# A change to a kernel

A Trainium2 kernel in raw Bass. Each change is traced through the code before it is run; then its result is given, and at the end why.

## The inputs

From the reference program:

~~~python
kernel_name = 'mk_hybrid_d4_jaxref_r8_7088c0'
~~~

The reference program's inputs, by name, type and shape:

~~~text
L0_attn_a_x: float32 [4, 512, 128]
L0_attn_a_c_attn_w: float32 [384, 128]
L0_attn_a_c_attn_b: float32 [384]
L0_attn_a_q2l_w: float32 [32, 8]
L0_attn_a_q2l_b: float32 [32]
L0_attn_a_kv2l_w: float32 [32, 8]
L0_attn_a_kv2l_b: float32 [32]
L0_attn_a_l2o_w: float32 [8, 32]
L0_attn_a_l2o_b: float32 [8]
L0_attn_a_wqk_w: float32 [32, 32]
L0_attn_a_wqk_b: float32 [32]
L0_attn_a_cproj_w: float32 [128, 128]
L0_attn_a_cproj_b: float32 [128]
L0_attn_b_w_qkv: float32 [384, 128]
L0_attn_b_w_fc: float32 [128, 128]
L0_attn_b_b_fc: float32 [128]
L0_attn_b_gamma: float32 [128]
L0_attn_b_beta: float32 [128]
L0_ffn_Wg: float32 [128, 8]
L0_ffn_W1: float32 [8, 128, 176]
L0_ffn_W2: float32 [8, 128, 176]
L0_ffn_W3: float32 [8, 176, 128]
L0_ffn_Ws1: float32 [128, 352]
L0_ffn_Ws2: float32 [128, 352]
L0_ffn_Ws3: float32 [352, 128]
L1_attn_a_norm_w: float32 [128]
L1_attn_a_a: float32 [16, 64, 64]
L1_attn_a_b: float32 [16, 8, 64]
L1_attn_a_c: float32 [16, 64, 8]
L1_attn_a_skip: float32 [16, 8]
L1_attn_a_w_out: float32 [128, 128]
L1_attn_a_b_out: float32 [128]
L1_attn_b_Wqkv: float32 [384, 128]
L1_attn_b_bqkv: float32 [384]
L1_attn_b_Wproj: float32 [128, 128]
L1_attn_b_bproj: float32 [128]
L1_attn_b_scale: float32 []
L1_ffn_router_weight: float32 [16, 128]
L1_ffn_e_bias: float32 [16]
L1_ffn_gate_w: float32 [16, 64, 128]
L1_ffn_up_w: float32 [16, 64, 128]
L1_ffn_down_w: float32 [16, 128, 64]
L1_ffn_sh_gate_w: float32 [128, 128]
L1_ffn_sh_up_w: float32 [128, 128]
L1_ffn_sh_down_w: float32 [128, 128]
L2_attn_a_in_proj_w: float32 [512, 128]
L2_attn_a_conv_w: float32 [256, 4]
L2_attn_a_conv_b: float32 [256]
L2_attn_a_x_proj_w: float32 [96, 256]
L2_attn_a_dt_proj_w: float32 [256, 64]
L2_attn_a_dt_proj_b: float32 [256]
L2_attn_a_A_log: float32 [256, 16]
L2_attn_a_D: float32 [256]
L2_attn_a_out_proj_w: float32 [128, 256]
L2_attn_b_in_proj_w: float32 [512, 128]
L2_attn_b_conv_w: float32 [256, 4]
L2_attn_b_conv_b: float32 [256]
L2_attn_b_x1_proj_w: float32 [40, 256]
L2_attn_b_dt1_proj_w: float32 [256, 8]
L2_attn_b_dt1_proj_b: float32 [256]
L2_attn_b_A1_log: float32 [256, 16]
L2_attn_b_D1: float32 [256]
L2_attn_b_x2_proj_w: float32 [40, 256]
L2_attn_b_dt2_proj_w: float32 [256, 8]
L2_attn_b_dt2_proj_b: float32 [256]
L2_attn_b_A2_log: float32 [256, 16]
L2_attn_b_D2: float32 [256]
L2_attn_b_out_proj_w: float32 [128, 256]
L2_ffn_w1_w: float32 [512, 128]
L2_ffn_w1_s: float32 [512]
L2_ffn_w2_w: float32 [512, 128]
L2_ffn_w2_s: float32 [512]
L2_ffn_h1_w: float32 [512, 512]
L2_ffn_h1_s: float32 [512]
L2_ffn_h2_w: float32 [512, 512]
L2_ffn_h2_s: float32 [512]
L2_ffn_w3_w: float32 [128, 512]
L2_ffn_w3_s: float32 [128]
L3_attn_a_Wq: float32 [256, 128]
L3_attn_a_Wk: float32 [256, 128]
L3_attn_a_Wv: float32 [256, 128]
L3_attn_a_Wo: float32 [128, 256]
L3_attn_b_Wk: float32 [128, 128]
L3_attn_b_Wv: float32 [128, 128]
L3_attn_b_Wr: float32 [128, 128]
L3_attn_b_Wo: float32 [128, 128]
L3_attn_b_time_decay: float32 [128]
L3_attn_b_time_first: float32 [128]
L3_ffn_phi_w: float32 [2048, 128]
L3_ffn_phi_b: float32 [2048]
L3_ffn_expert_w: float32 [64, 128, 128]
L3_ffn_expert_b: float32 [64, 128]
~~~

## The kernel

This version passes the check below. Parts that the changes do not touch are left out, as marked.

~~~python
from contextlib import ExitStack, contextmanager
import numpy as np
import concourse.bass as bass
from concourse import mybir
F32 = mybir.dt.float32
BF16 = mybir.dt.bfloat16
F16 = mybir.dt.float16
U32 = mybir.dt.uint32
ALU = mybir.AluOpType
ACT = mybir.ActivationFunctionType
AX = mybir.AxisListType
P = 128
BATCH, TIME = 4, 512
TOKENS = BATCH * TIME
CHUNK = 512
CHUNKS = TOKENS // CHUNK
# ... lines 17 to 21 left out
class Core:
    def __init__(self, nc):
        self.nc = nc
        self.count = 0
        self.spent = []
        self.fetch = None
@contextmanager
def stage(g, semaphores):
# ... lines 30 to 32 left out
    with ExitStack() as ctx:
        def sb(name, shape, dtype=F32):
            return ctx.enter_context(nc.sbuf_tensor(f"{name}_{n}", shape, dtype))
        sems = [nc.alloc_semaphore(f"{name}_{n}") for name in semaphores.split()]
        if g.spent:
            nc.clear_and_free_semaphores(g.spent)
        yield sb, sems
        g.spent = sems
def warm(nc, g, home, count):
    for _ in range(count):
        nc.tensor.matmul(home, g.ident_bf, g.bf_small[:, 0:CHUNK], start=True, stop=True)
def chunk(tensor, b):
    return tensor[:, bass.ds(b * CHUNK, CHUNK)]
def fixed(tensor, j):
# ... lines 47 to 54 stand in the diff
        if self.arrived:
            pe.wait_ge(self.arrived[c], 16)
        nc.tensor.matmul(self.centre[c], g.centre, fixed(g.resid, c), start=True, stop=True).then_inc(self.centred, 1)
    def mean_chunk(self, pe, c):
        nc, g = self.g.nc, self.g
        pe.wait_ge(self.squared, c + 1)
        if c >= 2:
            pe.wait_ge(self.logged, c - 1)
        nc.tensor.matmul(self.var[c % 2], g.mean_of, self.sq[:, c, :], start=True, stop=True).then_inc(self.var_ready, 1)
    def tensor(self, pe, first=0, last=CHUNKS):
        for c in range(first, last):
            if c == first:
                self.centre_chunk(pe, c)
            if c + 1 < last:
                self.centre_chunk(pe, c + 1)
            self.mean_chunk(pe, c)
    def scalar(self, act, first=0, last=CHUNKS):
        nc, g = self.g.nc, self.g
        def square(c):
            act.wait_ge(self.centred, c + 1)
            nc.scalar.activation(self.sq[:, c, :], self.centre[c], ACT.Square).then_inc(self.squared, 1)
        def invert(c):
            act.wait_ge(self.var_ready, c + 1)
            nc.scalar.activation(self.rstd[:, c, :], self.var[c % 2], ACT.Ln, bias=g.eps5).then_inc(self.logged, 1)
            act.wait_ge(self.logged, c + 1)
            nc.scalar.activation(self.rstd[:, c, :], self.rstd[:, c, :], ACT.Exp, scale=-0.5).then_inc(self.rstd_ready, 1)
        if first == 0:
            nc.scalar.preload_act_table_set("natural_log_exp_and_others")
        for c in range(first, last):
            if c == first:
                square(c)
            if c + 1 < last:
                square(c + 1)
            invert(c)
# ... lines 89 to 95 stand in the diff
    ITEMS = STEP * QT
    TURNS = CHUNKS * GROUPS
    RING, VALUES, FIRST = 12, 3, 1
    SCALE = LAT ** -0.5
    PARTS_DMA = 12 * 16
    MAXIMA = slice(96, 96 + 2 * STEP)
    with stage(g, InnerNorm.SEMAPHORES + " table_cast qkv_ready qkv_kept lat_ready turned roped qk_ready x_kept q1_kept k1_kept rest_ready k2_kept q2_kept low_kept "
                  "vlat_ready vl_kept v2_ready v_kept stacked0 stacked1 cleared score_ready max_ready maxt_ready hi_kept m_placed "
                  "st_ready exp_ready weighed logged inv_ready y_kept out_ready resid_done biased bounced_k bounced_q rows_set "
                  "max_twice sums_kept den_ready choice_made trimmed") as (sb, sems):
        (qkv_ready, qkv_kept, lat_ready, turned, roped, qk_ready, x_kept, q1_kept, k1_kept, rest_ready, k2_kept, q2_kept, low_kept,
         vlat_ready, vl_kept, v2_ready, v_kept, stacked0, stacked1, cleared, score_ready, max_ready, maxt_ready, hi_kept, m_placed,
         st_ready, exp_ready, weighed, logged, inv_ready, y_kept, out_ready, resid_done, biased, bounced_k, bounced_q, rows_set,
         max_twice, sums_kept, den_ready, choice_made, trimmed) = sems[7:]
        table_cast = sems[6]
        stacked, bounced = (stacked0, stacked1), (bounced_k, bounced_q)
        spread = nc.dram_tensor("a_spread", (GROUPS, 2, 3, P, CHUNK), BF16).ap()
# ... lines 113 to 135 left out
        norm = InnerNorm(g, sems[:6], bank[2:6], bank[0:2], pt[:, 0:CHUNKS, :], pt[:, CHUNKS:2 * CHUNKS, :], g.x_loaded)
# ... lines 137 to 147 left out
        with nc.Block() as block:
            @block.tensor
            def _(pe):
# ... lines 151 to 160 left out
                def latents(i, m):
# ... lines 162 to 170 left out
                    else:
                        pe.wait_ge(turned, m * 4 + 1)
# ... lines 173 to 175 left out
                    elif i:
                        pe.wait_ge(turned, m * 4 + 2)
                    nc.tensor.matmul(high(m), w[src + "_s"][:, at], qkv[:, i, :], start=True, stop=True).then_inc(lat_ready, 1)
                def queries(m):
                    pe.wait_ge(turned, m * 4 + 4)
                    pe.wait_ge(roped, m * 2 + 1)
                    nc.tensor.matmul(high(m), w["wqk"], qr[:, :], start=True, stop=True).then_inc(qk_ready, 1)
                def value_latents(m):
                    c, grp = m // GROUPS, m % GROUPS
                    pe.wait_ge(qkv_kept, c * 3 + 3)
                    pe.wait_ge(turned, m * 4 + 3)
# ... lines 187 to 281 left out
                for i in range(TURNS * ITEMS + 3):
                    m, n = i // ITEMS, i % ITEMS
                    ahead, nxt = m + 2 < TURNS, m + 1 < TURNS
                    third, turn = m + 3 < TURNS, (m + 3) % GROUPS == 0
# ... lines 286 to 326 left out
            def _(act):
# ... lines 328 to 379 left out
                for i in range(TURNS * ITEMS):
# ... lines 381 to 385 left out
                    nc.scalar.activation(pt[:, i % RING, kt * P:CHUNK], bank[i % 2][:, kt * P:CHUNK], ACT.Exp,
                                         scale=SCALE).then_inc(exp_ready, 1)
# ... lines 388 to 449 left out
            def _(dve):
                def rope(i, m):
# ... lines 452 to 454 left out
                    nc.vector.scalar_tensor_tensor(out=rc[:, :], in0=low(m), scalar=w[bias], in1=w["cos"],
                                                   op0=ALU.add, op1=ALU.mult).then_inc(turned, 1)
                    dve.wait_ge(lat_ready, m * 4 + 2 * i + 2)
                    nc.vector.scalar_tensor_tensor(out=rs[:, :], in0=high(m), scalar=w[bias + "_s"], in1=w["sin"],
                                                   op0=ALU.add, op1=ALU.mult).then_inc(turned, 1)
                    dve.wait_ge(turned, m * 4 + 2 * i + 2)
# ... lines 461 to 466 left out
                def left(i, m):
# ... lines 468 to 470 left out
                    nc.vector.tensor_tensor(rest[:, i, :], (kr, x)[i][:, :], (kp, qp)[i][:, m % 2, 0, :], ALU.subtract).then_inc(rest_ready, 1)
                def third(i, m):
# ... lines 473 to 475 left out
                    nc.vector.tensor_tensor((kp, qp)[i][:, m % 2, 2, :], rest[:, i, :], (kp, qp)[i][:, m % 2, 1, :],
                                            ALU.subtract).then_inc(low_kept, 1)
# ... lines 478 to 495 left out
                def place_maxima(m):
                    dve.wait_ge(hi_kept, m + 1)
                    nc.vector.scalar_tensor_tensor(out=qs1[MAXIMA, m % GROUPS, :, :],
# ... lines 499 to 501 left out
                                                   op0=ALU.mult, op1=ALU.subtract).then_inc(m_placed, 1)
# ... lines 503 to 510 left out
                dve.wait_ge(g.loaded["l0a"], 16)
# ... lines 512 to 529 left out
                dve.wait_ge(g.loaded["c32"], 16)
# ... lines 531 to 535 left out
                for m in range(TURNS):
                    ahead, nxt = m + 2 < TURNS, m + 1 < TURNS
                    further, turn = m + 3 < TURNS, (m + 3) % GROUPS == 0
# ... lines 539 to 569 left out
def chosen(nc, link, sb, name, values, pick, width):
    top = sb(f"{name}_top", [P, TILES, 8])
# ... lines 572 to 580 left out
    return top, rest
def linked(dve, step, between):
    count = [0]
    def link(ins):
        count[0] += 1
        ins.then_inc(step, 1)
        between(count[0])
        dve.wait_ge(step, count[0])
    def skip():
        count[0] += 1
    return link, skip
class TopTwoRouter:
# ... lines 593 to 598 stand in the diff
    def scalar(self, nc, act, step):
        act.wait_ge(step, 5)
        nc.scalar.activation(self.e[:], self.e[:], ACT.Exp).then_inc(step, 1)
    def vector(self, nc, dve, step, sb, scores, weights, between):
        link, skip = linked(dve, step, between)
        top, picked = chosen(nc, link, sb, "r_e", scores[:], 2, 8)
        den = sb("r_den", [P, TILES])
        wide = [P, TILES, 8]
        link(nc.vector.tensor_tensor(self.e[:], scores[:], top[:, :, 0:1].broadcast_to(wide), ALU.subtract))
        dve.wait_ge(step, 6)
        skip()
        link(nc.vector.tensor_tensor(picked[:], picked[:], self.e[:], ALU.mult))
        link(nc.vector.tensor_reduce(den[:], picked[:], AX.X, ALU.add))
        link(nc.vector.reciprocal(den[:], den[:]))
        return nc.vector.tensor_tensor(weights, picked[:], den[:].unsqueeze(2).broadcast_to(wide), ALU.mult)
class GroupedRouter:
# ... lines 615 to 620 stand in the diff
        self.g = g
    def scalar(self, nc, act, step):
        pass
    def vector(self, nc, dve, step, sb, scores, weights, between):
        link, _ = linked(dve, step, between)
        wide = [P, TILES, 16]
        biased = sb("r_biased", wide)
# ... lines 628 to 652 left out
        link(nc.vector.tensor_reduce(total[:], weights, AX.X, ALU.add))
        link(nc.vector.tensor_scalar(total[:], total[:], self.TINY, None, ALU.add))
        link(nc.vector.reciprocal(total[:], total[:]))
        link(nc.vector.tensor_scalar(total[:], total[:], self.SCALE, None, ALU.mult))
        return tt(weights, weights, total[:].unsqueeze(2).broadcast_to(wide), ALU.mult)
def gated_experts(g, router):
    nc, bank, w = g.nc, g.bank, g.w[router.pack]
    experts, LAG = router.experts, router.LAG
    order = router.shared + router.routed
    SHARED, ROUTED, EACH = len(router.shared), len(router.routed), len(order)
# ... lines 663 to 668 stand in the diff
        return [(0, cut - m * P, m * P // router.width), (cut - m * P, P, cut // router.width)]
# ... lines 670 to 683 stand in the diff
        flat = sb("r_flat", [P, CHUNK])
        router.e = sb("r_exp", [P, TILES, 8])
        with nc.Block() as block:
            @block.tensor
            def _(pe):
                def gate_up(i):
                    c, m = i // EACH, order[i % EACH]
                    if i < 2:
                        pe.wait_ge(norm.normed, 2 * i + 2)
                    elif i == 2:
# ... lines 694 to 705 stand in the diff
                    if k == 0 and c < 2:
                        pe.wait_ge(norm.logged, CHUNKS)
                    elif k == 0:
                        pe.wait_ge(resid_done, c - 1)
                    if k < SHARED:
                        pe.wait_ge(product_done, i + 1)
                    else:
                        pe.wait_ge(weighed, routed_before(i) + 1)
                    nc.tensor.matmul(bank[4 + c % 2], w["down"][:, m * P:(m + 1) * P], hid[:, i % RING, :],
                                     start=(k == 0), stop=(k == EACH - 1)).then_inc(down_done, 1)
                def logits():
                    for t in range(TILES):
                        if t % QT == 0:
                            pe.wait_ge(norm.normed, t // QT + 1)
                        mm = nc.tensor.matmul(LOGITS[:, t * experts:(t + 1) * experts], g.normed[:, t * P:(t + 1) * P],
                                              w["router"], start=True, stop=True)
                    mm.then_inc(logit_ready, 1)
                def turn():
                    pe.wait_ge(weight_ready, 1)
                    for t in range(TILES):
                        at = slice(32 * (t // QT), 32 * (t // QT) + 32)
                        mm = nc.tensor.matmul(TURNED[at, t % QT * P:(t % QT + 1) * P], weights[:, t, :], g.ident,
                                              start=True, stop=True)
                    mm.then_inc(turned, 1)
                norm.tensor(pe)
                pe.wait_ge(g.loaded[router.pack], 16)
                for i in range(ALL + LAG):
                    if i == router.LOGITS_AT:
# ... lines 734 to 751 stand in the diff
                        act.wait_ge(turned, 1)
                        nc.scalar.copy(flat[:, :], TURNED).then_inc(turn_kept, 1)
# ... lines 754 to 763 stand in the diff
                    dve.wait_ge(up_ready, i + 1)
# ... lines 765 to 772 stand in the diff
                    dve.wait_ge(product_done, i + 1)
                    nc.vector.tensor_tensor(hid[:, i % RING, :], hid[:, i % RING, :], share[:, n % SLOTS, :],
                                            ALU.mult).then_inc(weighed, 1)
                def add(c):
                    dve.wait_ge(down_done, (c + 1) * EACH)
                    nc.vector.tensor_tensor(fixed(g.resid, c), fixed(g.resid, c), bank[4 + c % 2], ALU.add).then_inc(resid_done, 1)
# ... lines 779 to 787 stand in the diff
                for i in range(sum(map(len, router.BESIDE.values())) + 1, ALL + LAG + 3):
                    if i < ALL:
                        product(i)
                    j = i - LAG + router.AHEAD
                    if 0 <= j < ALL and j % EACH >= SHARED:
                        weigh(j)
                    j = i - LAG - 2
                    if j >= 0 and j % EACH == EACH - 1:
                        add(j // EACH)
            @block.sync
            def _(sp):
                if g.fetch:
                    g.fetch(sp)
                sp.wait_ge(turn_kept, 1)
                sp.dma_start(wide.rearrange("c e t -> (c e) t"), flat[:, :]).then_inc(stored, 16)
                sp.wait_ge(stored, 16)
                for n in range(CHUNKS * ROUTED):
                    if n >= SLOTS:
                        sp.wait_ge(weighed, n - SLOTS + 1)
                    for low, high, e in pieces(router.routed[n % ROUTED]):
                        sp.dma_start(share[low:high, n % SLOTS, :], wide[n // ROUTED, e:e + 1, :].broadcast_to([high - low, CHUNK])
                                     ).then_inc(spread_in[n % SLOTS], 16)
# ... lines 810 to 813 left out
def plain_attention(g):
    nc, bank, w = g.nc, g.bank, g.w["l0b"]
    SCALE = P ** -0.5
    Q, K, V, H = bank[0], bank[1], bank[2], bank[3]
    with stage(g, InnerNorm.SEMAPHORES + " q_ready k_ready v_ready q_kept k_kept vsum_ready score_ready max_ready negated exp_ready "
                  "sum_inv row_ready diag_ready spread_ready fc_ready fc_kept scaled h_ready centred squared var_ready logged "
                  "rstd_ready normed resid_done") as (sb, sems):
        (q_ready, k_ready, v_ready, q_kept, k_kept, vsum_ready, score_ready, max_ready, negated, exp_ready, sum_inv, row_ready,
         diag_ready, spread_ready, fc_ready, fc_kept, scaled, h_ready, centred, squared, var_ready, logged, rstd_ready, normed,
         resid_done) = sems[6:]
        norm = InnerNorm(g, sems[:6], bank[0:4], bank[4:6], sb("n_sq", [P, CHUNKS, CHUNK]), sb("n_rs", [P, CHUNKS, CHUNK]))
# ... lines 825 to 834 left out
        part = sb("p_part", [P, CHUNK])
        h = sb("p_h", [P, CHUNK])
        sq = sb("p_sq", [P, CHUNK])
        rstd = sb("p_rstd", [P, CHUNK])
        t = sb("p_t", [P, CHUNK])
        with nc.Block() as block:
            @block.tensor
            def _(pe):
                def queries(b):
# ... lines 844 to 846 left out
                    if b >= 2:
                        pe.wait_ge(scaled, b - 1)
# ... lines 849 to 874 left out
                def spread(b):
# ... lines 876 to 880 left out
                def centre(b):
# ... lines 882 to 886 left out
                    nc.tensor.matmul(H, g.centre, h[:, :], start=True, stop=True).then_inc(centred, 1)
                def mean(b):
                    pe.wait_ge(squared, b + 1)
                    pe.wait_ge(fc_kept, min(b + 2, CHUNKS))
                    nc.tensor.matmul(V, g.mean_of, sq[:, :], start=True, stop=True).then_inc(var_ready, 1)
                norm.tensor(pe)
                pe.wait_ge(g.loaded["l0b"], 16)
# ... lines 894 to 914 left out
            def _(act):
                def log(b):
# ... lines 917 to 919 left out
                    nc.scalar.activation(rstd[:, :], V, ACT.Ln, bias=g.eps5).then_inc(logged, 1)
                def root(b):
                    act.wait_ge(logged, b + 1)
                    nc.scalar.activation(rstd[:, :], rstd[:, :], ACT.Exp, scale=-0.5).then_inc(rstd_ready, 1)
# ... lines 924 to 1003 left out
def recurrent_heads(g):
    nc, bank, w = g.nc, g.bank, g.w["l1a"]
    PAIRS, BLOCK = 8, 32
    GROUP = PAIRS // 2
    WIDTH = GROUP * BATCH
    BLOCKS, SPAN, RING = TIME // BLOCK, 128, 64
    RAISED, X_RAISED = 2.0 ** 15, 2.0 ** 12
    PRODUCTS = ((0, 0), (0, 1), (1, 0), (1, 1), (2, 0))
    ITEMS = PAIRS * len(PRODUCTS)
    with stage(g, InnerNorm.SEMAPHORES + " weights_bounded a1_kept a_split b_raised b1_kept b_rest b2_kept b_rest2 b3_kept b_spread "
# ... lines 1014 to 1026 left out
        sq = sb("h_sq", [P, TOKENS])
        rms = sb("h_rms", [P, TOKENS])
        xt = sb("h_xt", [P, TIME, BATCH])
        x_parts = sb("h_xparts", [P, 2, TIME, BATCH], F16)
# ... lines 1031 to 1034 left out
        norm = InnerNorm(g, sems[:6], bank[0:4], bank[4:6], early[:, 0], early[:, 1])
        def columns_of(blk, grp):
            return bank[2 * (blk % 2) + grp].rearrange("p (s c) -> p s c", c=WIDTH)
        with nc.Block() as block:
            @block.tensor
            def _(pe):
# ... lines 1041 to 1072 left out
                def advance(i, grp):
                    here = columns_of(i // BLOCK, grp)[:, i % BLOCK, :]
# ... lines 1075 to 1114 left out
            def _(act):
# ... lines 1116 to 1129 left out
                for i in range(TIME):
                    blk, s = divmod(i, BLOCK)
                    for grp in range(2):
                        if i:
                            act.wait_ge(drive[grp], i)
                        nc.scalar.activation(now[:, grp, :], columns_of(blk, grp)[:, s, :], ACT.Tanh,
                                             scale=RAISED ** -2).then_inc(state[grp], 1)
            @block.gpsimd
            def _(pool):
# ... lines 1139 to 1164 left out
                def cut_inputs(blk):
                    steps = slice(blk * BLOCK, (blk + 1) * BLOCK)
                    nc.gpsimd.tensor_copy(x_parts[:, 0, steps, :], xt[:, steps, :]).then_inc(x1_kept, 1)
                    pool.wait_ge(x1_kept, blk + 1)
                    nc.gpsimd.tensor_tensor(x_parts[:, 1, steps, :], xt[:, steps, :], x_parts[:, 0, steps, :], ALU.subtract).then_inc(x_split, 1)
# ... lines 1170 to 1175 left out
            def _(dve):
# ... lines 1177 to 1181 left out
                def scale(j):
# ... lines 1183 to 1228 left out
    nc, bank, w = g.nc, g.bank, g.w["l1b"]
# ... lines 1230 to 1236 left out
        norm = InnerNorm(g, sems[:6], bank[0:4], bank[4:6], sb("n_sq", [P, CHUNKS, CHUNK]), sb("n_rs", [P, CHUNKS, CHUNK]))
# ... lines 1238 to 1344 left out
                nc.vector.tensor_scalar(fall[:, :], w["scale"], -1.0, None, ALU.mult).then_inc(falls_ready, 1)
# ... lines 1346 to 1355 left out
                def add(b):
                    dve.wait_ge(out_ready, b + 1)
                    nc.vector.scalar_tensor_tensor(out=fixed(g.resid, b), in0=OUT, scalar=w["bproj"], in1=fixed(g.resid, b),
                                                   op0=ALU.add, op1=ALU.add).then_inc(resid_done, 1)
# ... lines 1360 to 1382 left out
def scans_and_dense(g):
    nc, bank = g.nc, g.bank
    one, two, ffn = g.w["l2a"], g.w["l2b"], g.w["l2f"]
    N, TAPS, HID = 16, 4, 4
    JOBS, TURNS = 2 * CHUNKS, 3 * CHUNKS
    STEPS, SLOTS = TURNS * N, 2 * N
    PRE, SPARE, PICK_C = bank[0], bank[2], bank[3]
# ... lines 1390 to 1393 left out
    FIRST = 3
# ... lines 1395 to 1435 left out
    def pre_rounds(t):
        found = {}
# ... lines 1438 to 1449 left out
        return sorted(found, key=found.get)
# ... lines 1451 to 1460 left out
    with stage(g, InnerNorm.SEMAPHORES + " tables_cast decay_ready negated through_ready minus_ready taps_ready turned_over conv_ready conv_kept z_there z_kept "
# ... lines 1462 to 1472 left out
        wide = nc.dram_tensor(f"s_wide_{g.count}", (TURNS, 32, CHUNK), F32).ap()
        decay = sb("s_decay", [P, 3, 2 * N])
        skip = sb("s_skip", [P, 2, 2])
        through = sb("s_through", [P, 2, 2, P])
# ... lines 1477 to 1494 left out
        norm = InnerNorm(g, sems[:6], bank[4:8], bank[2:4], dbu[:, 0:4, 0, :], dbu[:, 0:4, 1, :])
# ... lines 1496 to 1513 left out
        def turned(q, half):
# ... lines 1515 to 1524 left out
        with nc.Block() as block:
            @block.tensor
            def _(pe):
# ... lines 1528 to 1601 left out
                def centre(j):
# ... lines 1603 to 1740 left out
                def tail_hidden(i, n):
                    home = (bank[1], bank[3], SPARE)[n % 3]
# ... lines 1743 to 1821 left out
            def _(act):
# ... lines 1823 to 1826 left out
                def decays(s, half):
# ... lines 1828 to 1838 left out
                    nc.scalar.activation(DECAYS[i % 3], delta[:, t % 2, half, :], ACT.Exp,
                                         scale=decay[:, a, half * N + n:half * N + n + 1]).then_inc(da_ready, 1)
# ... lines 1841 to 1852 left out
                def squash(ju, jz):
# ... lines 1854 to 1997 left out
                def tail_acts(i):
                    nc.scalar.preload_act_table_set("gelu_and_others")
                    for n in range(2 * HID):
                        act.wait_ge(t_act, 2 * HID * i + n + 1)
                        scale = ffn["sh1" if n < HID else "sh2"][:, n % HID:n % HID + 1]
                        nc.scalar.activation(tail_tile(n // HID, n % HID), (bank[1], bank[3], SPARE)[n % 3], ACT.Gelu,
                                             scale=scale).then_inc(t_acted, 1)
# ... lines 2005 to 2098 left out
            def _(dve):
# ... lines 2100 to 2122 left out
                def gate(j, half):
# ... lines 2124 to 2128 left out
                def add(j):
                    dve.wait_ge(pre_ready, pre_at[("out", j)] + 1)
                    x = fixed(g.resid, j % CHUNKS)
                    nc.vector.tensor_tensor(x, x, PRE, ALU.add).then_inc(pre_free, 1)
# ... lines 2133 to 2242 left out
def unit_attention(g):
    nc, bank, w = g.nc, g.bank, g.w["l3a"]
# ... lines 2245 to 2247 left out
    with stage(g, InnerNorm.SEMAPHORES + " proj_ready v_ready lowered exp_ready raised squared ss_ready rooted logged inv_ready unit_ready "
# ... lines 2249 to 2256 left out
        left = sb("u_left", [96, TOKENS])
        y = sb("u_y", [P, 2, 2, CHUNK])
        ORDER = (0, 2, 1, 3)
        norm = InnerNorm(g, sems[:6], (bank[6], bank[7], bank[0], bank[1]), bank[4:6], qk[:, 1, :, :], st)
# ... lines 2261 to 2263 left out
        with nc.Block() as block:
# ... lines 2265 to 2358 left out
            def _(act):
# ... lines 2360 to 2370 left out
                def invert(b, p):
                    if b >= CHUNKS:
                        return
                    part = e[:, 2 * p:2 * p + 2, :]
# ... lines 2375 to 2413 left out
            def _(pool):
                nc.gpsimd.memset(vw[:, :, :, :, HD:2 * HD], 1.0).then_inc(ones_set, 1)
                pool.wait_ge(g.loaded["l3f"], 16)
                whole, part = g.w["l3f"]["phi_b"], g.bias_parts
# ... lines 2418 to 2428 left out
            def _(dve):
# ... lines 2430 to 2442 left out
                def unit(b, p):
                    if b >= CHUNKS:
                        return
                    part = qk[:, b % 2, 2 * p:2 * p + 2, :]
# ... lines 2447 to 2477 left out
                def add(b):
                    dve.wait_ge(out_ready, b + 1)
                    nc.vector.tensor_tensor(fixed(g.resid, b), fixed(g.resid, b), bank[5], ALU.add).then_inc(resid_done, 1)
# ... lines 2481 to 2499 left out
def decayed_sum(g):
    nc, bank, w = g.nc, g.bank, g.w["l3b"]
    HOME = ((6, 7, 0), (1, 2, 3))
    with stage(g, InnerNorm.SEMAPHORES + " rate_ready decay_ready bonus_ready filled spread first_set proj_ready k_kept gate_ready kv_ready "
# ... lines 2504 to 2506 left out
        norm = InnerNorm(g, sems[:6], bank[0:4], bank[4:6], sb("n_sq", [P, CHUNKS, CHUNK]), sb("n_rs", [P, CHUNKS, CHUNK]))
# ... lines 2508 to 2512 left out
        gate = sb("w_gate", [P, 2, CHUNK])
        s = sb("w_s", [P, 1 + CHUNK])
        both = sb("w_both", [P, CHUNK])
# ... lines 2516 to 2581 left out
                def add(b):
                    dve.wait_ge(out_ready, b + 1)
                    nc.vector.tensor_tensor(fixed(g.resid, b), fixed(g.resid, b), bank[4 + b % 2], ALU.add).then_inc(resid_done, 1)
# ... lines 2585 to 2601 left out
def soft_experts(g):
    nc, bank, w = g.nc, g.bank, g.w["l3f"]
    SLOTS, EXPERTS, SLOT = 2048, 64, 32
# ... lines 2605 to 2609 left out
    with ExitStack() as ctx:
        yt = ctx.enter_context(nc.sbuf_tensor(f"x_yt_{g.count}", [P, STILES, P], F32))
        with stage(g, InnerNorm.SEMAPHORES + " turned xt_kept logit_ready max_ready lowered raw_kept exp_ready "
# ... lines 2613 to 2640 left out
            z, rstd = share[:, 0, :], share[:, 1, :]
# ... lines 2642 to 2644 left out
            def turn(n, q):
                return bank[LATE[q]] if n >= TILES - 2 else TURN
            def home(u):
# ... lines 2648 to 2654 left out
            def part(n, c):
                return shares(n)[:, c * CHUNK:(c + 1) * CHUNK]
            def most(n, c):
# ... lines 2658 to 2975 left out
def blocks(shape, places):
# ... lines 2977 to 3004 left out
def weight_parts(a):
# ... lines 3006 to 3032 left out
    def down(*ms):
# ... lines 3034 to 3089 left out
    of_expert = blocks((64, 2048), [(e, 32 * e, np.ones((1, 32))) for e in range(64)])
    parts["l3f"] = [("phi", a[n + "phi_w"].T), ("phi_b", blocks((96, 2048), [(r, 0, a[n + "phi_b"][None, :]) for r in (0, 32, 64)])), ("phi_bc", columns(a[n + "phi_b"])),
# ... lines 3092 to 3094 left out
def build(nc, args, places, first=0, last=99):
    g = Core(nc)
    with ExitStack() as ctx:
        def sb(name, shape, dtype=F32):
            return ctx.enter_context(nc.sbuf_tensor(name, shape, dtype))
        g.resid = sb("resid", [P, TOKENS])
        g.normed = sb("normed", [P, TOKENS])
        g.mark = sb("mark", [P, 1])[:, :]
        g.mark2 = sb("mark2", [P, 2])
# ... lines 3104 to 3110 stand in the diff
                tensors[k] = sb(f"w_{k}", [P, widths[k]])[:, :]
                g.w[k] = {name: tensors[k][0:r, o:o + c] for name, (r, o, c) in places[k].items()}
                g.loaded[k] = nc.alloc_semaphore(f"loaded_{k}")
        tensors = {}
        place_weights(("c32", "l2a"), sb)
        bf = sb("c_bf", [P, widths["cbf"] + widths["picks"]], BF16)
        cbf = {name: bf[0:r, o:o + c] for name, (r, o, c) in places["cbf"].items()}
        cbf |= {name: bf[0:r, widths["cbf"] + o:widths["cbf"] + o + c] for name, (r, o, c) in places["picks"].items()}
        c32 = g.w["c32"]
        g.ident_bf, g.before, g.ones3 = (cbf[n] for n in ("ident", "before", "ones3"))
        g.pick_c = cbf["pick_c"].rearrange("p (n m) -> p n m", m=P)
        (g.mean_of, g.ident, g.ones, g.causal, g.same8, g.same64, g.mod32, g.pair_of, g.iota, g.eps5, g.eps4, g.minus,
         g.one, g.eps6, g.is_rest, g.own_row, g.centre) = (
            c32[n] for n in ("mean_of", "ident", "ones", "causal", "same8", "same64", "mod32", "pair_of", "iota", "eps5",
                             "eps4", "minus", "one", "eps6", "is_rest", "own_row", "centre"))
        g.ones_row = g.ones[0:1, :]
# ... lines 3127 to 3131 left out
        g.loaded["l0a_first"] = nc.alloc_semaphore("loaded_l0a_first")
        g.bf_small = bf[:, 0:widths["cbf"]]
        g.pick_table = args["picks"]
        def fetch_of(ended, blocks):
            def fetch(sp):
                if g.fetch is None:
                    return
                for k in ended:
                    sp.wait_ge(g.loaded[k], 16)
                for k in blocks:
                    sp.dma_start(tensors[k], args[k]).then_inc(g.loaded[k], 16)
                g.fetch = None
            return fetch
        def load_first():
            few = places["c32"]["mean_of"][1] + P
            some = places["l0a"]["kv2l"][1] + 4 * P
            with nc.Block() as block:
                @block.sync
                def _(sp):
                    sp.dma_start(tensors["c32"][:, 0:few], args["c32"][:, 0:few]).then_inc(norms_loaded, 16)
                    sp.dma_start(fixed(g.resid, 0), fixed(args["x"], 0)).then_inc(g.x_loaded[0], 16)
                    sp.dma_start(tensors["l0a"][:, 0:some], args["l0a"][:, 0:some]).then_inc(g.loaded["l0a_first"], 16)
                    sp.dma_start(tensors["l0a"][:, some:], args["l0a"][:, some:]).then_inc(g.loaded["l0a"], 16)
                    for c in range(1, CHUNKS):
                        sp.dma_start(fixed(g.resid, c), fixed(args["x"], c)).then_inc(g.x_loaded[c], 16)
                    sp.dma_start(g.wide, args["cbf"]).then_inc(g.table_loaded, 16)
                    sp.dma_start(tensors["c32"][:, few:], args["c32"][:, few:]).then_inc(g.loaded["c32"], 16)
                    for k in ("l2a",):
                        sp.dma_start(tensors[k], args[k]).then_inc(g.loaded[k], 16)
# ... lines 3161 to 3174 left out
        for part, blocks in ((slice(0, 1), ("l0a",)), (slice(1, 4), ("l0f", "l0b")),
                             (slice(4, 8), ("l1a", "l1f", "l1b")),
                             (slice(8, 9), ("l2f", "l2b")), (slice(9, 13), ("l3a", "l3f", "l3b"))):
            if "l0f" in blocks:
                place_weights(["l1a"], lambda name, shape: longer.enter_context(nc.sbuf_tensor(name, shape, F32)))
            with ExitStack() as turn:
                place_weights([k for k in blocks if k not in tensors],
                              lambda name, shape: turn.enter_context(nc.sbuf_tensor(name, shape, F32)))
                if "l0a" in blocks:
                    g.wide = turn.enter_context(nc.sbuf_tensor("c_wide", [P, widths["cbf"]], F32))[:, :]
                    load_first()
# ... lines 3186 to 3191 stand in the diff
                    if first <= i < last:
                        layer(g)
            if "l1a" in blocks:
                longer.close()
        out_stored = nc.alloc_semaphore("out_stored")
        with nc.Block() as block:
            @block.sync
            def _(sp):
                for k in ended:
                    sp.wait_ge(g.loaded[k], 16)
# ... lines 3202 to 3205 left out
class Banks:
    def __init__(self, psum):
        self.psum = psum
    def __getitem__(self, at):
        return self.psum[:, at[0], at[1]]
def packed(inputs):
    cbf, picks, c32 = constants()
    every = {"c32": c32, "cbf": cbf, "picks": picks} | weight_parts(inputs)
    arrays, places = {}, {}
    for k, parts in every.items():
        rows, o, places[k] = [], 0, {}
# ... lines 3217 to 3222 left out
def kernel(**inputs):
# ... lines 3224 to 3228 left out
    arrays, places = packed(inputs)
# ... lines 3230 to 3240 left out
~~~

## The check

Each version is built for the chip and then run in the instruction-level simulator with its race detector on. The run must end, and the outputs must be finite and agree with the reference within bounds. A version can fail by a data race, a semaphore race, a deadlock, NaN or inf, wrong values, a read of memory that it has not written, or a refusal by the build. The simulator fills memory that was never written with NaN and refuses most reads of bytes that still belong to an earlier tile.

## Change 1, to the kernel above

~~~diff
--- before.py
+++ after.py
@@ -47,8 +47,8 @@
     return tensor[:, j * CHUNK:(j + 1) * CHUNK]
 class InnerNorm:
     SEMAPHORES = "n_centred n_squared n_var n_logged n_rstd n_normed"
-    def __init__(self, g, sems, centre, var, sq, rstd, arrived=None):
-        self.g, self.centre, self.var, self.sq, self.rstd, self.arrived = g, centre, var, sq, rstd, arrived
+    def __init__(self, g, sems, centre, var, sq, rstd, arrived=None, raised=None):
+        self.g, self.centre, self.var, self.sq, self.rstd, self.arrived, self.raised = g, centre, var, sq, rstd, arrived, raised
         self.centred, self.squared, self.var_ready, self.logged, self.rstd_ready, self.normed = sems
     def centre_chunk(self, pe, c):
         nc, g = self.g.nc, self.g
@@ -89,7 +89,11 @@
     def vector(self, dve, c):
         nc, g = self.g.nc, self.g
         dve.wait_ge(self.rstd_ready, c + 1)
-        nc.vector.tensor_tensor(fixed(g.normed, c), self.centre[c], self.rstd[:, c, :], ALU.mult).then_inc(self.normed, 1)
+        if self.raised:
+            nc.vector.scalar_tensor_tensor(out=fixed(g.normed, c), in0=self.centre[c], scalar=self.raised, in1=self.rstd[:, c, :],
+                                           op0=ALU.mult, op1=ALU.mult).then_inc(self.normed, 1)
+        else:
+            nc.vector.tensor_tensor(fixed(g.normed, c), self.centre[c], self.rstd[:, c, :], ALU.mult).then_inc(self.normed, 1)
 def latent_attention(g):
     nc, bank, w = g.nc, g.bank, g.w["l0a"]
     HEADS, HD, LAT, GROUPS, STEP = 16, 8, 32, 4, 4
@@ -593,6 +597,8 @@
     pack, squash, experts = "l0f", ACT.Copy, 8
     shared, routed, width = (11, 12, 13), tuple(range(11)), 176
     LAG, AHEAD, LOGITS_AT, SQUASH_AT, EXP_AT, TURN_AT, KEEP_AT = 15, 2, 1, 1, 5, 9, 9
+    TURN_MOST_AT, TOP_AT, SPREAD_MOST_AT, SCALE_AT, CUT_AT = 3, 1, 4, 2, (5, 6, 9)
+    WEIGHTS_EARLY = False
     BESIDE = {2: (1,), 4: (2,), 5: (3, 4), 9: (5,)}
     def __init__(self, g):
         self.g = g
@@ -615,6 +621,8 @@
     pack, squash, experts = "l1f", ACT.Sigmoid, 16
     shared, routed, width = (8,), tuple(range(8)), 64
     LAG, AHEAD, LOGITS_AT, SQUASH_AT, EXP_AT, TURN_AT, KEEP_AT = 24, 2, 1, 1, None, 17, 17
+    TURN_MOST_AT, TOP_AT, SPREAD_MOST_AT, SCALE_AT, CUT_AT = 1, 0, 2, 1, (2, 3, 5)
+    WEIGHTS_EARLY = True
     BESIDE = {n: (k + 1,) for k, n in enumerate((3, 6, 8, 9, 10, 12, 13, 14, 15, 17, 18, 19, 20, 21, 22))}
     SCALE, TINY = 2.5, 1e-20
     def __init__(self, g):
@@ -663,6 +671,17 @@
     ALL = CHUNKS * EACH
     RING, SLOTS, PIECES = LAG + 3, 12, 2 * 16
     LOGITS, TURNED = bank[6], bank[7]
+    X_RAISED = 2.0 ** 12
+    CUT_FROM, SOON, PARTS_RING = EACH, 4, 6
+    COLS = w["down"].shape[1]
+    cut, scale = g.cut[router.pack], g.cut_scale[router.pack]
+    most, inverse, raising, lowering, both_scale, out_scale = (scale[:, k:k + 1] for k in range(6))
+    W_RAISED, H_RAISED, SMALLEST = 2.0 ** 14, 0.5, 1e-9
+    MATRICES = 2
+    makes_cuts = router.pack not in g.cuts_made
+    g.cuts_made.add(router.pack)
+    def cut_of(part, matrix, m):
+        return cut[:, part, matrix * COLS + m * P:matrix * COLS + (m + 1) * P]
     def pieces(m):
         edges = [k * router.width for k in range(experts) if m * P < k * router.width < (m + 1) * P]
         cut = edges[0] if edges else m * P + P // 2
@@ -670,14 +689,21 @@
     def routed_before(i):
         return i // EACH * ROUTED + max(0, i % EACH - SHARED)
     with stage(g, InnerNorm.SEMAPHORES + " gate_ready up_ready gated product_done weighed down_done resid_done cleared logit_ready "
-                  "score_kept step weight_ready turned turn_kept stored " + " ".join(f"spread{k}" for k in range(SLOTS))) as (sb, sems):
+                  "score_kept step weight_ready turned turn_kept stored found_most x1_kept x_cut most_kept most_turned top_kept most_spread scaled "
+                  "scales_ready hi_made raised lo_made " + " ".join(f"spread{k}" for k in range(SLOTS))) as (sb, sems):
         (gate_ready, up_ready, gated, product_done, weighed, down_done, resid_done, cleared, logit_ready, score_kept, step,
-         weight_ready, turned, turn_kept, stored) = sems[6:21]
-        spread_in = sems[21:]
+         weight_ready, turned, turn_kept, stored, found_most, x1_kept, x_cut, most_kept, most_turned, top_kept, most_spread, scaled,
+         scales_ready, hi_made, raised, lo_made) = sems[6:33]
+        spread_in = sems[33:]
         wide = nc.dram_tensor(f"f_wide_{g.count}", (CHUNKS, 32, CHUNK), F32).ap()
         gate = sb("f_gate", [P, 2, CHUNK])
         hid = sb("f_hid", [P, RING, CHUNK])
-        norm = InnerNorm(g, sems[:6], bank[0:4], bank[4:6], hid[:, RING - 2 * CHUNKS:RING - CHUNKS, :], hid[:, RING - CHUNKS:RING, :])
+        norm = InnerNorm(g, sems[:6], bank[0:4], bank[4:6], hid[:, RING - 2 * CHUNKS:RING - CHUNKS, :], hid[:, RING - CHUNKS:RING, :],
+                         raised=X_RAISED)
+        x_parts = sb("f_xparts", [P, 2, TOKENS], F16)
+        left = sb("f_left", [P, PARTS_RING * CHUNK])
+        top = sb("f_top", [1, 1])
+        found = sb("f_found", [P, 3])
         share = sb("f_share", [P, SLOTS, CHUNK])
         scores = sb("r_scores", [P, TILES, experts])
         weights = sb("r_weights", [P, TILES, 32])
@@ -694,12 +720,33 @@
                         pe.wait_ge(norm.normed, CHUNKS)
                     if i >= 2:
                         pe.wait_ge(gated, i - 1)
+                    if i >= CUT_FROM:
+                        if i % EACH == 0:
+                            pe.wait_ge(x_cut, c)
+                        if makes_cuts and i == CUT_FROM:
+                            pe.wait_ge(lo_made, 1)
+                        three_products(bank[i % 2 * 2], 0, m, c).then_inc(gate_ready, 1)
+                        pe.wait_ge(product_done, i - 1)
+                        if makes_cuts and i == CUT_FROM:
+                            pe.wait_ge(lo_made, 2)
+                        three_products(bank[i % 2 * 2 + 1], 1, m, c).then_inc(up_ready, 1)
+                        return
                     nc.tensor.matmul(bank[i % 2 * 2], w["gate"][:, m * P:(m + 1) * P], fixed(g.normed, c),
                                      start=True, stop=True).then_inc(gate_ready, 1)
                     if i >= 2:
                         pe.wait_ge(product_done, i - 1)
                     nc.tensor.matmul(bank[i % 2 * 2 + 1], w["up"][:, m * P:(m + 1) * P], fixed(g.normed, c),
                                      start=True, stop=True).then_inc(up_ready, 1)
+                def three_products(home, matrix, m, c):
+                    nc.tensor.matmul(home, cut_of(0, matrix, m), fixed(x_parts[:, 0, :], c), start=True, stop=False)
+                    nc.tensor.matmul(home, cut_of(0, matrix, m), fixed(x_parts[:, 1, :], c), start=False, stop=False)
+                    return nc.tensor.matmul(home, cut_of(1, matrix, m), fixed(x_parts[:, 0, :], c), start=False, stop=True)
+                def turn_most():
+                    pe.wait_ge(most_kept, 1)
+                    nc.tensor.matmul(LOGITS[0:1, CHUNK - P:CHUNK], most, g.ident, start=True, stop=True).then_inc(most_turned, 1)
+                def spread_most():
+                    pe.wait_ge(top_kept, 1)
+                    nc.tensor.matmul(LOGITS[:, CHUNK - P - 1:CHUNK - P], g.ones_row, top[:, :], start=True, stop=True).then_inc(most_spread, 1)
                 def down(i):
                     c, k = i // EACH, i % EACH
                     m = order[k]
@@ -734,18 +781,27 @@
                         logits()
                     if i == router.TURN_AT:
                         turn()
+                    if makes_cuts and i == router.TURN_MOST_AT:
+                        turn_most()
+                    if makes_cuts and i == router.SPREAD_MOST_AT:
+                        spread_most()
                     if i < ALL:
                         gate_up(i)
                     if i >= LAG:
                         down(i - LAG)
             @block.scalar
             def _(act):
+                def make_hi(matrix):
+                    if matrix == 0:
+                        act.wait_ge(scales_ready, 1)
+                    nc.scalar.activation(cut[:, 0, matrix * COLS:(matrix + 1) * COLS], w[("gate", "up", "down")[matrix]], ACT.Copy,
+                                         scale=raising).then_inc(hi_made, 1)
                 norm.scalar(act)
                 for i in range(ALL):
                     if i == router.SQUASH_AT:
                         act.wait_ge(logit_ready, 1)
                         nc.scalar.activation(scores[:], LOGITS[:, 0:TILES * experts].rearrange("p (t e) -> p t e", e=experts),
-                                             router.squash).then_inc(score_kept, 1)
+                                             router.squash, scale=1.0 / X_RAISED).then_inc(score_kept, 1)
                     if i == router.EXP_AT:
                         router.scalar(nc, act, step)
                     if i == router.KEEP_AT:
@@ -754,10 +810,35 @@
                     act.wait_ge(gate_ready, i + 1)
                     if i >= 2:
                         act.wait_ge(product_done, i - 1)
-                    nc.scalar.activation(gate[:, i % 2, :], bank[i % 2 * 2], ACT.Silu).then_inc(gated, 1)
+                    nc.scalar.activation(gate[:, i % 2, :], bank[i % 2 * 2], ACT.Silu,
+                                         scale=inverse if i >= CUT_FROM else 1.0 / X_RAISED).then_inc(gated, 1)
+                    if makes_cuts and i in router.CUT_AT[0:2]:
+                        make_hi(router.CUT_AT.index(i))
             @block.gpsimd
             def _(pool):
+                def cut_inputs(c):
+                    pool.wait_ge(norm.normed, c + 1)
+                    nc.gpsimd.tensor_copy(fixed(x_parts[:, 0, :], c), fixed(g.normed, c)).then_inc(x1_kept, 1)
+                    pool.wait_ge(x1_kept, c)
+                    nc.gpsimd.tensor_tensor(fixed(x_parts[:, 1, :], c), fixed(g.normed, c), fixed(x_parts[:, 0, :], c), ALU.subtract).then_inc(x_cut, 1)
+                def make_lo(matrix):
+                    kind = ("gate", "up", "down")[matrix]
+                    if matrix == 0:
+                        pool.wait_ge(scales_ready, 1)
+                    else:
+                        pool.wait_ge(lo_made, matrix)
+                    nc.gpsimd.tensor_scalar(left[:, 0:COLS], w[kind], raising, None, ALU.mult).then_inc(raised, 1)
+                    pool.wait_ge(raised, matrix + 1)
+                    pool.wait_ge(hi_made, matrix + 1)
+                    here = slice(matrix * COLS, (matrix + 1) * COLS)
+                    nc.gpsimd.tensor_tensor(cut[:, 1, here], left[:, 0:COLS], cut[:, 0, here], ALU.subtract).then_inc(lo_made, 1)
                 nc.gpsimd.memset(weights[:], 0.0).then_inc(cleared, 1)
+                cut_inputs(1)
+                if makes_cuts:
+                    make_lo(0)
+                    make_lo(1)
+                cut_inputs(2)
+                cut_inputs(3)
             @block.vector
             def _(dve):
                 def product(i):
@@ -765,8 +846,30 @@
                     dve.wait_ge(gated, i + 1)
                     if i >= RING:
                         dve.wait_ge(down_done, i - RING + 1)
-                    nc.vector.tensor_tensor(hid[:, i % RING, :], gate[:, i % 2, :], bank[i % 2 * 2 + 1],
-                                            ALU.mult).then_inc(product_done, 1)
+                    nc.vector.scalar_tensor_tensor(out=hid[:, i % RING, :], in0=bank[i % 2 * 2 + 1],
+                                                   scalar=inverse if i >= CUT_FROM else 1.0 / X_RAISED,
+                                                   in1=gate[:, i % 2, :], op0=ALU.mult, op1=ALU.mult).then_inc(product_done, 1)
+                    if makes_cuts and i == router.TOP_AT:
+                        dve.wait_ge(most_turned, 1)
+                        nc.vector.tensor_reduce(top[:, :], LOGITS[0:1, CHUNK - P:CHUNK], AX.X, ALU.max).then_inc(top_kept, 1)
+                    if makes_cuts and i == router.SCALE_AT:
+                        make_scales()
+                def find_most(matrix):
+                    if matrix == 0:
+                        dve.wait_ge(g.loaded[router.pack], 16)
+                    nc.vector.tensor_reduce(found[:, matrix:matrix + 1], w[("gate", "up", "down")[matrix]], AX.X, ALU.max,
+                                            apply_absolute_value=True).then_inc(found_most, 1)
+                def keep_most():
+                    dve.wait_ge(found_most, MATRICES)
+                    nc.vector.tensor_reduce(most, found[:, 0:MATRICES], AX.X, ALU.max).then_inc(most_kept, 1)
+                def make_scales():
+                    dve.wait_ge(most_spread, 1)
+                    nc.vector.tensor_scalar(most, LOGITS[:, CHUNK - P - 1:CHUNK - P], SMALLEST, None, ALU.max).then_inc(scaled, 1)
+                    dve.wait_ge(scaled, 1)
+                    nc.vector.reciprocal(lowering, most).then_inc(scaled, 1)
+                    nc.vector.tensor_scalar(inverse, most, 1.0 / (W_RAISED * X_RAISED), None, ALU.mult)
+                    dve.wait_ge(scaled, 2)
+                    nc.vector.tensor_scalar(raising, lowering, W_RAISED, None, ALU.mult).then_inc(scales_ready, 1)
                 def weigh(i):
                     n = routed_before(i)
                     dve.wait_ge(spread_in[n % SLOTS], (n // SLOTS + 1) * PIECES)
@@ -779,9 +882,19 @@
                 def between(n):
                     for i in router.BESIDE.get(n, ()):
                         product(i)
+                if makes_cuts and router.WEIGHTS_EARLY:
+                    for matrix in range(MATRICES):
+                        find_most(matrix)
+                    keep_most()
                 for c in range(CHUNKS):
                     norm.vector(dve, c)
+                if makes_cuts and not router.WEIGHTS_EARLY:
+                    find_most(0)
                 product(0)
+                if makes_cuts and not router.WEIGHTS_EARLY:
+                    for matrix in range(1, MATRICES):
+                        find_most(matrix)
+                    keep_most()
                 dve.wait_ge(score_kept, 1)
                 dve.wait_ge(cleared, 1)
                 router.vector(nc, dve, step, sb, scores, weights[:, :, 0:experts], between).then_inc(weight_ready, 1)
@@ -3104,7 +3217,7 @@
         psum = ctx.enter_context(nc.psum_tensor("psum", [P, 8, CHUNK], F32))
         g.bank = [psum[:, i, :] for i in range(8)]
         g.banks = Banks(psum)
-        g.loaded, g.w = {}, {}
+        g.loaded, g.w, g.cut, g.cut_scale, g.cuts_made = {}, {}, {}, {}, set()
         widths = {k: sum(c for _, _, c in v.values()) for k, v in places.items()}
         def place_weights(blocks, sb):
             for k in blocks:
@@ -3186,6 +3299,11 @@
                 else:
                     g.fetch = fetch_of(ended, blocks + ("l1a",) if "l0f" in blocks else [k for k in blocks if k != "l1a"])
                 ended = blocks
+                for k in blocks:
+                    if "gate" in places[k]:
+                        wide = 2 * places[k]["gate"][2]
+                        g.cut[k] = turn.enter_context(nc.sbuf_tensor(f"cut_{k}", [P, 2, wide], F16))
+                        g.cut_scale[k] = turn.enter_context(nc.sbuf_tensor(f"scale_{k}", [P, 8], F32))
                 if "l3f" in blocks:
                     g.bias_parts = turn.enter_context(nc.sbuf_tensor("bias_parts", [96, 2048], BF16))
                 for i, layer in list(enumerate(layers))[part]:
~~~

### Trace

1. Hunks in order.
 - `InnerNorm` takes `raised`. `vector` then writes `g.normed` as centre times 4096 times rstd.
 - Router constants: `TURN_MOST_AT, TOP_AT, SPREAD_MOST_AT, SCALE_AT, CUT_AT, WEIGHTS_EARLY`.
 - `gated_experts` gets views of `g.cut` (F16) and `g.cut_scale`, 12 new semaphores, and `x_parts`, `left`, `top`, `found`.
 - PE: `three_products` from item `CUT_FROM` on; `turn_most` and `spread_most` write into `LOGITS` (bank 6).
 - ACT: squash and Silu get scales; `make_hi` writes `cut[:, 0]`.
 - Pool: `cut_inputs`, `make_lo`.
 - DVE: scaled `product`, `find_most`, `keep_most`, `make_scales`, and a reduce over bank 6.
 - `build` allocates `cut_{k}` and `scale_{k}` per block with a gate.

2. Semaphore slices. After the six norm names come 15 old names (6 to 20) and 12 new ones (21 to 32). `sems[6:33]` holds 27 and the unpacking lists 27; `spread_in = sems[33:]` gets 12. The keyword `raised=X_RAISED` does not touch the semaphore `raised`, and `pieces` has its own local `cut`.

3. Ranges. A normalised row of 128 centred values is at most about 11.3, times 4096 about 46,300, below the F16 limit 65,504. Weights reach 2^14, and the rest about 4. Squash scales by 1/4096, Silu and the up product by 1/4096 or `inverse` = most/(2^14·2^12). The dropped low-by-low product is near 2^-22. Values agree.

4. Sizes. Order lengths are 14 and 9, so down has at least 1792 and 1152 columns if packed by m, and `left` has 6·512 = 3072. New bytes for l0f: cut 14,336, x_parts 8,192, left 12,288, small rest. The total cannot be formed, because most allocations are left out. Is every new operand legal? Pool touches SBUF only; each DVE op has at most one PSUM input; `top` is [1,1] in SBUF against `ones_row` [1,128], giving [128,1]. A Copy activation with a pointer scale is consistent with what the Trainium skill's ScalarE page says of ACTIVATE: scale may be an immediate or a per-partition pointer.

5. `cut_inputs(c)` runs for c = 1, 2, 3. `x1_kept` becomes 1, 2, 3 and the waits are c, so each Pool subtract follows its own copy. `x_cut` becomes 1, 2, 3; PE waits `x_cut >= c` at the first item of chunk c. In `make_lo`, `lo_made >= 1` guards reuse of `left`, and `hi_made >= matrix + 1` guards the read of `cut[:, 0]`. These close.

6. `make_scales`: `inverse` carries no increment. Is its reader ordered? `raising` follows on the same FIFO engine and increments `scales_ready`; ACT waits on that in `make_hi` before item 14 or 9, and later `product_done` values are also from DVE. In a first layer the chain covers it, provided DVE completes in order, which its FIFO queue supports.

7. Deadlock, l0f. DVE does find_most(0), product(0), find_most(1), keep_most. Product(1), at router step 2, waits `most_turned`; PE reaches item 3 with `gated >= 1` and `product_done >= 1`, both present. PE item 4 needs `product_done >= 2` inside gate_up(3), and product(1) increments before its top wait. Product(2) then waits `most_spread`, which item 4 gives. ACT `make_hi(0)` after item 5 needs `scales_ready` from product(2). PE item 14 waits `lo_made`, which Pool gives without PE. It moves.

8. Deadlock, l1f. `find_most` runs before the norms, PE item 1 does turn_most after logits, product(0) waits `most_turned`, item 2 does spread_most after `top_kept`, product(1) at step 3 makes the scales, ACT items 2 and 3 make the high parts, PE item 9 waits `lo_made`. It also moves.

9. Bank 6. Logits fill columns 0 to 127 (l0f) or 0 to 255 (l1f); `most_turned` data sit in 384 to 511, the spread in 383. No bytes overlap. Is the bank itself kept to one engine at a time? The Trainium skill's PSUM page says two engines on the same bank and quadrant collide even at disjoint columns, reads against reads included.

10. l1f by hand. PE at i = 1 runs `logits()`, whose last matmul does `mm.then_inc(logit_ready, 1)`, then at once `turn_most()`. Its only wait is `pe.wait_ge(most_kept, 1)`, satisfied long before since `keep_most()` precedes the norms. ACT at i = 1 waits `logit_ready` and reads `LOGITS[:, 0:TILES * experts]`, all 128 partitions. So the matmul into `LOGITS[0:1, CHUNK - P:CHUNK]`, partition 0, and the squash read in quadrant 0 start from the same event. Nothing orders them: `score_kept` is awaited by DVE only, after product(0).

11. The next access repeats this. Product(0) with `TOP_AT = 0` waits `most_turned` and reduces row 0 of bank 6, before `dve.wait_ge(score_kept, 1)`. ACT may still be reading 256 elements. `spread_most` at i = 2 waits `top_kept`, which says nothing of `score_kept` either.

12. l0f has the same hole. `turn_most` at i = 3 is preceded by waits on `gated >= 1` (item 0, before the squash), `product_done >= 1` and `most_kept`, none after `score_kept`. There two gate_up rounds lie between, so overlap in time is unlikely, though the order is still missing. Its `TOP_AT = 1` and spread come after DVE's `score_kept` wait and are ordered.

13. Remaining places. `x_parts` has one writer per part and chunk; `cut` persists when `makes_cuts` is false, with the scales. `hid`'s norm slots are reused as before.

14. Weighing: arithmetic, counts and progress close. The open fault is the bank 6 sharing, unordered in l0f and nearly certain to coincide in l1f, where PE writes right after the logits that release ACT's read. The bytes are disjoint, so a detector that looks at bytes alone would let it by; that and the unseen space total are the doubts. The forecast is a PSUM bank conflict between the squash and the maximum's turn.

Verdict before the run: it fails with a data race (chance of passing: 42 in 100).

### Result

The version failed with a data race.

~~~text
PsumBankConflict: PSUM bank conflict (core 0): Activation READ(psum) and the earlier PE WRITE(psum) both use PSUM bank 6, partitions 0-31, and nothing orders them: the earlier instruction is PE instruction #1373 and engine Activation is only synchronized with PE instructions through #1368.
Prior Instruction I-5522 :  PE Matmult wait:S[most_kept_2]>=1 out=[dt.float32@psum_set+3456:[[4096, 1], [1, 128]]] in=[dt.float32@w_c32_set+258:[[1569, 128], [1, 128]], dt.float32@scale_l0f_set:[[8, 128], [1, 1]]] start_tensor_calc=True stop_tensor_calc=True tile_size=(128, 32) tile_position=(0, 0)  update:S[most_turned_2]++1
Current Instruction I-6073 : ACT Activation wait:S[logit_ready_2]>=1 out=[dt.float32@r_scores_2_set:[[128, 128], [1, 128]]] in=[dt.float32@psum_set+3072:[[4096, 128], [1, 128]], 0, 0.000244140625, 0] func=ActivationFunctionType.Copy  update:S[score_kept_2]++1
~~~

## Trying a fix

Step 12 found this fault: `scale_l0f_set` places it in l0f. PE #1373 is `turn_most`, writing bank 6, partitions 0-31; Activation's squash, released by `logit_ready_2`, knows PE only through #1368. PE must await `score_kept` before `turn_most`, which also mends l1f from steps 10 and 11.

~~~diff
--- before.py
+++ after.py
@@ -744,4 +744,5 @@
                 def turn_most():
                     pe.wait_ge(most_kept, 1)
+                    pe.wait_ge(score_kept, 1)
                     nc.tensor.matmul(LOGITS[0:1, CHUNK - P:CHUNK], most, g.ident, start=True, stop=True).then_inc(most_turned, 1)
                 def spread_most():
~~~

The squash now ends before the turn's write. `most_turned`, `top_kept` and `most_spread` chain the later accesses to bank 6 behind it. No deadlock follows: Activation needs only item 0's gate and `logit_ready` for the squash, and PE issues both before `turn_most` in l0f and l1f. No count or space changes. What remains is a hidden second fault, such as the unsignalled write of `inverse` or a value bound, so a pass is likely but not certain. Chance of passing: 82 in 100.

The patched version passed the check.

The run confirms that the added `score_kept` wait closes the bank 6 conflict, in `l0f` and with the same line in `l1f`; the patched version was not run on a chip. The patch cures the fault. It gives up only the overlap of the squash with `turn_most` and with the PE work queued behind it, and no part of the change. The feared second fault, such as the unsignalled write of `inverse`, did not show.

## Why change 1 failed

The deciding rule, from the message and the Trainium skill's PSUM page, goes by bank and quadrant, not by bytes. Before the change, the printed lines of the stage write bank 6 nowhere after the logits, so the squash's read had no rival. On a chip, an overlap in time raises `PSUM_COLLISION`, and the colliding read mostly returns wrong data.

The trace in hindsight. Steps 9 to 12 decided it, and step 12 holds the reported pair. Its waits, `gated >= 1`, `product_done >= 1` and `most_kept`, recount correctly, as do the columns 384 to 511 and the 27 unpacked semaphores. Step 7's "which Pool gives without PE" is too strong: `make_lo` waits `scales_ready` and `hi_made`, which need `spread_most()` at PE item 4 and the gate matmuls through item 6. Those come before item 14, so its conclusion stands. Step 14's doubt about a detector that looks at bytes alone is settled: the columns are disjoint and the conflict was still reported. Its doubt about space is settled too, since the build produced a program. Step 12's "overlap in time is unlikely" was a guess about timing, and the check asks for order. The failing run stopped in `l0f`, so it did not show the `l1f` faults of steps 10 and 11; the patched version's wait on `score_kept` closes both.

To carry over. When a change adds a read or a write of a PSUM bank, even in unused columns, check that it is ordered, before or after, against every other engine's access to that bank and quadrant, reads included, and count which item's increment each existing wait really covers.
